# A change to a kernel

A Trainium2 kernel in raw Bass. Each change is traced through the code before it is run; then its result is given, and at the end why.

## The inputs

From the reference program:

~~~python
kernel_name = 'mk_prb_d2_jaxref_r8_400f1a'
~~~

The reference program's inputs, by name, type and shape:

~~~text
L0_attn_hidden_states: float32 [4, 512, 128]
L0_attn_w_q: float32 [1024, 128]
L0_attn_w_k: float32 [256, 128]
L0_attn_w_v: float32 [256, 128]
L0_attn_w_o: float32 [128, 1024]
L0_attn_w_kgen: float32 [3, 128]
L0_attn_b_kgen: float32 [3]
L0_attn_w_conv: float32 [128, 1, 3]
L0_attn_b_conv: float32 [128]
L0_ffn_ln1_w: float32 [128]
L0_ffn_ln1_b: float32 [128]
L0_ffn_w_qkv: float32 [128, 384]
L0_ffn_w_proj: float32 [128, 128]
L0_ffn_ln2_w: float32 [128]
L0_ffn_ln2_b: float32 [128]
L0_ffn_gate_w: float32 [128, 8]
L0_ffn_gate_b: float32 [8]
L0_ffn_w1: float32 [8, 128, 512]
L0_ffn_w2: float32 [8, 512, 128]
L1_attn_WQ: float32 [128, 128]
L1_attn_WK: float32 [128, 128]
L1_attn_WV: float32 [128, 128]
L1_ffn_W_fc: float32 [512, 128]
L1_ffn_W_proj: float32 [128, 512]
~~~

## The kernel

This version passes the check below. Parts that the changes do not touch are left out, as marked.

~~~python
from contextlib import ExitStack
import numpy as np
import concourse.bass as bass
from concourse import mybir
F32 = mybir.dt.float32
F32R = mybir.dt.float32r
BF16 = mybir.dt.bfloat16
ALU = mybir.AluOpType
ACT = mybir.ActivationFunctionType
AX_X = mybir.AxisListType.X
P = 128
BATCH, SEQ, D = 4, 512, 128
NT = BATCH * SEQ // P
QT = SEQ // P
KT = SEQ // P
GROUPS = 4
HG = 4
HDA = 64
CH = 64
NCH = SEQ // CH
HDB = 8
ITERS = BATCH * GROUPS
EXPERTS, FF = 8, 512
FB = FF // P
EPS = 1e-5
# ... lines 26 to 28 left out
C_ID, C_NEG, C_SELB, C_BD, C_SELL, C_CAUSAL, C_COL = 0, 128, 256, 384, 512, 640, 768
C_N = 768 + 24
def constant_columns():
# ... lines 32 to 45 left out
    c[:, k + 3] = -1.0 * ((r % 32 >= 8) & (r % 32 < 16))
    for j in range(HG):
# ... lines 48 to 53 stand in the diff
    ("SA", 0, 0), ("SA", 0, 1), ("SA", 1, 0), ("PB", 0, 0), ("SA", 1, 1), ("PB", 0, 1), ("SA", 2, 0), ("PB", 1, 0),
    ("SA", 2, 1), ("PB", 1, 1), ("SA", 3, 0), ("PB", 2, 0), ("SA", 3, 1), ("PB", 2, 1), ("PB", 3, 0), ("PB", 3, 1),
    ("qA", 0), ("L",), ("r",), ("cw",), ("mB",), ("qA", 1), ("TOT",), ("kA",), ("ct",),
    ("SB", 0, 0), ("SB", 1, 0), ("cf",), ("cfh",), ("SB", 2, 0), ("cfl",), ("SB", 3, 0), ("PA", 0, 0), ("PA", 0, 1),
    ("VB", 0), ("PA", 1, 0), ("SB", 0, 1), ("PA", 1, 1), ("SB", 1, 1), ("BC", 0, 0), ("SB", 2, 1), ("BC", 0, 1),
    ("SB", 3, 1), ("PA", 2, 0), ("VB", 1), ("BC", 1, 0), ("PA", 2, 1), ("BC", 1, 1), ("LB",), ("PA", 3, 0),
    ("PA", 3, 1), ("BC", 2, 0), ("VA", 0), ("BC", 2, 1), ("mA", 0), ("BC", 3, 0), ("BC", 3, 1), ("mA", 1), ("yB",),
    ("VA", 1), ("qkB",), ("yA",)]
FILLS = ("SA", "PB", "BC", "SB", "yA", "yB", "qA", "kA", "qkB", "PA", "mA")
NEXT = ("qA", "kA", "qkB", "PA", "mA")
PRO_STEPS = [u for u in STEPS if u[0] in NEXT]
EPI_STEPS = [u for u in STEPS if u[0] not in NEXT]
# ... lines 66 to 70 left out
class Ring:
    def __init__(self, section, it):
        self.order, first = {"prologue": (PROLOGUE, 0), "body": (BODY, N_PRO),
                             "epilogue": (EPILOGUE, N_PRO + N_BODY * (ITERS - 1))}[section]
        self.place = {u: first + n for n, u in enumerate(self.order)}
        self.it = it
        self.section = section
    def slot(self, use):
        return self.place[use] % SLOTS
    def before(self, use):
        n = self.order.index(use)
        return self.order[n - SLOTS] if n >= SLOTS else None
    def filled(self, use):
        n = self.place[use] + 1
        return self.it * N_BODY + n if self.section == "body" else n
def build(nc, x, w_q, w_k, w_v, w_o, w_kgen, b_kgen, w_conv, b_conv, ln1_w, ln1_b, w_qkv, w_proj,
          ln2_w, ln2_b, gate_w, gate_b, w1, w2, c_wq, c_wk, c_wv, w_fc, w_pj, consts, out):
    with ExitStack() as ctx:
        def sb(name, shape, dt=F32):
            return ctx.enter_context(nc.sbuf_tensor(name, shape, dt))
        def sem(name):
            return ctx.enter_context(nc.semaphore(name))
# ... lines 93 to 95 left out
        acc1 = sb("acc1", [P, NT, D])
        acc2 = sb("acc2", [P, NT, D])
        hT = sb("hT", [P, BATCH * SEQ])
# ... lines 99 to 106 left out
        v_all = sb("v_all", [P, NT, GROUPS, HDA])
        vb_all = sb("vb_all", [P, NT, GROUPS * HG, HDB])
        QA = sb("QA", [P, HG, SEQ], F32R)
        QS = sb("QS", [P, HG, SEQ], F32R)
        KAh = sb("KAh", [P, SEQ], F32R)
        KS = sb("KS", [P, SEQ], F32R)
        QB = sb("QB", [P, SEQ], F32R)
# ... lines 114 to 116 left out
        VA = sb("VA", [P, KT, HDA])
        VB = sb("VB", [P, KT, HG, 32])
# ... lines 119 to 121 left out
        maxB = sb("maxB", [P, QT, P], BF16)
        cr = sb("cr", [P, SEQ])
        cw = sb("cw", [P, SEQ])
        ct = sb("ct", [P, SEQ])
        cf = sb("cf", [P, SEQ])
        cfh = sb("cfh", [P, SEQ], F32R)
        cfl = sb("cfl", [P, SEQ], F32R)
        oB = sb("oB", [P, SEQ])
# ... lines 130 to 135 stand in the diff
        kgb = sb("kgb", [P, 3])
        gb = sb("gb", [P, EXPERTS])
        gw = sb("gw", [P, EXPERTS])
        c_w = sb("c_w", [P, 3, D])
        ps = ctx.enter_context(nc.psum_tensor("ps", [P, 8, 512], F32))
        ident = cst[:, C_ID:C_ID + P]
        def col(n):
            return cst[:, C_COL + n:C_COL + n + 1]
        eAf = eA[:].rearrange("p a b c -> p (a b c)")
        eBf = eB[:].rearrange("p a b c -> p (a b c)")
# ... lines 146 to 158 stand in the diff
        s_w = sem("weights_loaded")
        s_qkv = sem("qkv_loaded")
        s_col = sem("columns_loaded")
        s_wpj = sem("wproj_loaded")
        s_chain = sem("vector_chain")
# ... lines 164 to 171 stand in the diff
        s_xt = sem("xn_transposed")
        s_xtc = sem("xn_copied")
        s_ut = sem("ln1_transposed")
        s_utc = sem("ln1_copied")
        s_ctx = sem("context_ready")
        s_dyn = sem("gate_filled")
        s_z = sem("gate_argument")
        s_ez = sem("gate_exponential")
# ... lines 180 to 185 stand in the diff
        s_zl = sem("ln2_low")
        s_gl = sem("gate_logits_filled")
        s_hot = sem("one_hot_ready")
# ... lines 189 to 225 left out
        s_oA = sem("outA_copied")
# ... lines 227 to 230 left out
        s_acc = sem("outputs_added")
# ... lines 232 to 238 left out
        s_ya = sem("expert_out_added")
# ... lines 240 to 246 left out
        s_ltc = sem("L1_transposed_copied")
        s_lo = sem("L1_out_filled")
# ... lines 249 to 257 stand in the diff
        block = ctx.enter_context(nc.Block())
        w1f = eAf[:, 0:1024].rearrange("p (u f) -> p u f", u=2)
        w2f = eAf[:, 1024:2048].rearrange("p (u n d) -> p u n d", u=2, n=FB)
# ... lines 261 to 267 stand in the diff
        w1h = spr[:, 0:1024].rearrange("p (u f) -> p u f", u=2)
        w1l = spr[:, 1024:2048].rearrange("p (u f) -> p u f", u=2)
        hot = sb("hot", [P, EXPERTS, NT])
# ... lines 271 to 277 stand in the diff
        pC = eBf[:, 1024:3072].rearrange("p (q t) -> p q t", q=QT)
# ... lines 279 to 290 stand in the diff
        N_PSET = 5 + 3 + 2 * 3 * GROUPS
        @block.sync
        def _(sp):
            for b in range(BATCH):
                sp.dma_start(acc1[:, b * QT:(b + 1) * QT, :], x_v[:, b * QT:(b + 1) * QT, :]).then_inc(s_x, 16)
            sp.dma_start(raw[:, 0:8, :], w_q.rearrange("(n p) d -> p n d", p=P)).then_inc(s_w, 16)
            sp.dma_start(raw[:, 8:10, :], w_k.rearrange("(n p) d -> p n d", p=P)).then_inc(s_w, 16)
            sp.dma_start(raw[:, 10:12, :], w_v.rearrange("(n p) d -> p n d", p=P)).then_inc(s_w, 16)
            sp.dma_start(raw[:, 12:20, :], w_o.rearrange("o (n d) -> o n d", d=P)).then_inc(s_w, 16)
            sp.dma_start(raw[:, 20:24, :], w_fc.rearrange("(n p) d -> p n d", p=P)).then_inc(s_w, 16)
            sp.dma_start(raw[:, 24:28, :], w_pj.rearrange("o (n d) -> o n d", d=P)).then_inc(s_w, 16)
# ... lines 302 to 308 stand in the diff
            w2_p = w2.rearrange("(i u) (n p) d -> i u p n d", u=2, p=P)
            with sp.Fori(1, EXPERTS // 2) as i:
                for u in range(2):
                    sp.wait_ge(s_yf, i * 8 + (4 * u + 4))
# ... lines 313 to 319 stand in the diff
        def _(pool):
# ... lines 321 to 341 left out
            for k in range(2):
                src = qkv_raw[:, k * P:(k + 1) * P].rearrange("p (a e) -> p a e", e=HDB)
                for r in range(3):
                    dst = w2all[:, :, k, :].rearrange("p g (j m) -> p g j m", m=32)[:, :, :, 1 + HDB * r:1 + HDB * (r + 1)]
# ... lines 346 to 361 left out
            def body(it, nxt):
# ... lines 363 to 374 left out
                g.tensor_tensor(cr[:], cr[:], cw[:], ALU.mult).then_inc(s_c1, 1)
                if nxt:
                    pool.wait_ge(s_KAh, it + 2)
                    copy_wA((it + 2) % GROUPS)
# ... lines 379 to 382 left out
            copy_wB(0)
# ... lines 384 to 394 stand in the diff
            act.dma_start(cst[:], consts).then_inc(s_cst, 16)
# ... lines 396 to 401 left out
            act.dma_start(gw[:], gate_w).then_inc(s_col, 16)
# ... lines 403 to 413 stand in the diff
            act.wait_ge(s_wt, 2)
            s.copy(wqT[:, 2:4], ps[:, 1, :].rearrange("p (g h e) -> p g h e", g=2, h=HG)).then_inc(s_wtc, 1)
            act.wait_ge(s_wt, 3)
            s.copy(wkT[:], ps[:, 2, 0:256].rearrange("p (g e) -> p g e", g=GROUPS)).then_inc(s_wtc, 1)
            s.copy(wvT, ps[:, 2, 256:512]).then_inc(s_wtc, 1)
            for n in range(2):
                act.wait_ge(s_wt, 4 + n)
                s.copy(woT[:, 4 * n:4 * n + 4, :], ps[:, 3 + n, :].rearrange("p (n d) -> p n d", n=4)).then_inc(s_wtc, 1)
            act.wait_ge(s_wt, 6)
            s.copy(wfcT[:], ps[:, 5, :]).then_inc(s_wtc, 1)
            act.wait_ge(s_wt, 7)
            s.copy(wpjT[:], ps[:, 6, :].rearrange("p (n d) -> p n d", n=4)).then_inc(s_wtc, 1)
            act.wait_ge(s_wt, 8)
# ... lines 427 to 434 stand in the diff
                s.activation(uT[:, b * SEQ:(b + 1) * SEQ], ps[:, 4 + b, :], ACT.Identity, scale=cols[:, 4:5],
# ... lines 436 to 446 stand in the diff
                return ps[:, 2 * r:2 * r + 2, :]
            def reciprocal(dst, src, count, bias, out_sem):
                s.activation(dst, src, ACT.Ln, bias=bias).then_inc(s_ln, 1)
                act.wait_ge(s_ln, count)
                s.activation(dst, dst, ACT.Exp, scale=-1.0).then_inc(out_sem, 1)
            def steps(which, it, ring):
                for use in which:
                    kind = use[0]
                    if kind in FILLS and kind not in ("PB", "PA", "BC", "yA", "yB"):
                        t = tile(ring, use)
                        act.wait_ge(ring_full, ring.filled(use))
                    if kind == "SA":
                        _, j, h = use
                        s.activation(eA[:, j, 2 * h:2 * h + 2, :], t, ACT.Exp, scale=SCALE_A).then_inc(s_eA, 1)
                    elif kind == "SB":
                        _, j, h = use
                        s.activation(eB[:, j, :, :], t, ACT.Exp, scale=SCALE_B).then_inc(s_eB, 1)
                    elif kind == "r":
                        act.wait_ge(s_L, it + 1)
                        reciprocal(cr[:], ps[:, 6, :], it * 3 + 1, 0.0, s_r)
                    elif kind == "ct":
                        act.wait_ge(s_tot, it + 1)
                        reciprocal(ct[:], ps[:, 6, :], it * 3 + 2, col(20), s_rt)
                    elif kind == "LB":
                        act.wait_ge(s_lb, it + 1)
                        reciprocal(rB[:], ps[:, 7, :], it * 3 + 3, 0.0, s_rB)
                    elif kind == "cfh":
                        act.wait_ge(s_cf, it + 1)
                        s.copy(cfh[:], cf[:]).then_inc(s_cfh, 1)
                    elif kind == "VB" and use[1] == 1:
                        act.wait_ge(s_otb, it + 1)
                        s.copy(oB[:], ps[:, 7, :]).then_inc(s_oB, 1)
                    elif kind == "VA":
                        act.wait_ge(s_ota, it * 2 + (use[1] + 1))
                        s.copy(oA[:, use[1], :], ps[:, 6, :]).then_inc(s_oA, 1)
                    elif kind == "qA":
                        s.copy(QS[:, 2 * use[1]:2 * use[1] + 2, :], t).then_inc(s_QS, 1)
                    elif kind == "kA":
                        s.copy(KAh[:], t[:, 0, :]).then_inc(s_KAh, 1)
                    elif kind == "mA":
                        s.copy(QS[64:96, 2 * use[1]:2 * use[1] + 2, :], t[64:96]).then_inc(s_shA, 1)
                    elif kind == "qkB":
                        s.copy(HB[:], t).then_inc(s_HB, 1)
            s.sem_inc(s_oB, 1)
# ... lines 491 to 508 stand in the diff
                for u in range(2):
                    act.wait_ge(s_m1[u], i * 16 + 16)
                    act.wait_ge(s_yf, i * 8 + (4 * u + 4))
                    s.copy(w1h[:, u, :], w1f[:, u, :]).then_inc(s_mh, 1)
                    for tb in range(BATCH):
                        t = 4 * u + tb
                        act.wait_ge(s_yf, i * 8 + (t + 7))
                        for h in range(2):
                            act.wait_ge(s_hf, i * 16 + (2 * t + h + 1))
                            s.activation(hid[:, t % 2, 2 * h:2 * h + 2, :], ps[:, 2 * h:2 * h + 2, :],
                                         ACT.Gelu_apprx_tanh).then_inc(s_hr, 1)
            deviation(3)
            for b in range(BATCH):
                act.wait_ge(s_yt, b + 1)
                s.copy(ynT[:, b * SEQ:(b + 1) * SEQ], ps[:, b, :]).then_inc(s_ytc, 1)
# ... lines 524 to 539 stand in the diff
        @block.tensor
        def _(pe):
            t = nc.tensor
            pe.wait_ge(s_cst, 16)
# ... lines 544 to 549 left out
            def transposed(src, bank, n):
# ... lines 551 to 582 stand in the diff
                    sema = {"SA": s_eA, "PA": s_maxA, "PB": s_maxB, "BC": s_wts}[kind]
                    return sema, it * 8 + (2 * use[1] + use[2] + 1 + 8 * (kind == "PA"))
# ... lines 585 to 588 left out
                return {"kA": (s_KS, it + 2), "qkB": (s_QB, it + 2), "yB": (s_acc, it * 2 + 3),
                        "yA": (s_acc, it * 2 + 4)}[kind]
            def open_tile(ring, use, it):
                last = ring.before(use)
# ... lines 593 to 599 stand in the diff
                        pe.wait_ge(s_shA, it * 2 + 2)
                    if n == 1:
                        pe.wait_ge(s_QB, it + 1)
                    else:
                        pe.wait_ge(s_acc, it * 2 + (1 + n // 2))
                r = ring.slot(use)
                return ps[:, 2 * r:2 * r + 2, :]
            def negated_rows(dst, src, q):
                return t.matmul(dst[:, q * P:(q + 1) * P], src, neg_bf[:], start=True, stop=True)
            def steps(which, it, ring):
                g_idx = it % GROUPS
                for use in which:
# ... lines 612 to 614 left out
                    if kind == "SA":
                        _, j, h = use
# ... lines 617 to 619 left out
                        for q in range(2):
                            kt = 2 * h + q
                            t.matmul(tile[:, q, :], KAh[:, kt * P:(kt + 1) * P], QA[:, j, :], start=True, stop=False)
                            mm = t.matmul(tile[:, q, :], KS[0:96, kt * P:(kt + 1) * P], QS[0:96, j, :], start=False, stop=True)
                    elif kind == "PB":
                        _, j, h = use
# ... lines 626 to 629 left out
                        for q in range(2):
                            k = 2 * h + q
                            mm = t.matmul(tile[:, q, :], QB[:, k * P:(k + 1) * P], KBj[:, j, :], start=True, stop=True)
# ... lines 633 to 691 left out
                    elif kind == "qA":
# ... lines 693 to 695 left out
                        for q in range(2):
                            mm = t.matmul(tile[:, q, :], wA[:, 2 * p + q].rearrange("p c e -> p (c e)"),
                                          hT[:, bass.ds((it + 1) // GROUPS * SEQ, SEQ)], start=True, stop=True)
                    elif kind == "kA":
                        mm = t.matmul(tile[:, 0, :], wA[:, HG].rearrange("p c e -> p (c e)"),
                                      hT[:, bass.ds((it + 1) // GROUPS * SEQ, SEQ)], start=True, stop=True)
                    elif kind == "qkB":
                        pe.wait_ge(s_wB, it + 2)
                        for k in range(2):
                            mm = t.matmul(tile[:, k, :], wB[:, k, :], uT[:, bass.ds((it + 1) // GROUPS * SEQ, SEQ)],
                                          start=True, stop=True)
                    elif kind == "PA":
                        _, j, h = use
# ... lines 709 to 711 left out
                        for q in range(2):
                            k = 2 * h + q
                            mm = t.matmul(tile[:, q, :], QA[:, j, k * P:(k + 1) * P], KAh[:], start=True, stop=True)
                    elif kind == "mA":
                        p = use[1]
                        pe.wait_ge(s_maxA, it * 8 + (4 * p + 12))
                        for j in range(2):
                            for q in range(QT):
                                mm = negated_rows(tile[:, j, :], maxA[:, q, 2 * p + j, :], q)
                    elif kind == "yB":
                        pe.wait_ge(s_yB, it + 1)
                        for q in range(QT):
                            mm = t.matmul(tile[:, 0, q * P:(q + 1) * P], oB[:, q * P:(q + 1) * P],
                                          wpP[:, bass.ds(g_idx, 1), :].rearrange("p n d -> p (n d)"), start=True, stop=True)
                    elif kind == "yA":
                        pe.wait_ge(s_oA, it * 2 + 4)
                        for q in range(QT):
                            for p in range(2):
                                mm = t.matmul(tile[:, 0, q * P:(q + 1) * P], oA[:, p, q * P:(q + 1) * P],
                                              woT[:, bass.ds(g_idx * 2 + p, 1), :].rearrange("p n d -> p (n d)"),
                                              start=(p == 0), stop=(p == 1))
# ... lines 733 to 751 stand in the diff
                def outputs(n):
                    u, tb = n // BATCH, n % BATCH
# ... lines 754 to 759 stand in the diff
                                          w2f[:, u, f, :], start=(f == 0), stop=(f == FB - 1))
                    mm.then_inc(s_yf, 1)
                for n in range(8):
                    u, tb = n // BATCH, n % BATCH
# ... lines 764 to 766 left out
                    for h in range(2):
                        pe.wait_ge(s_hr, i * 16 + (2 * n + h + 1))
                        for q in range(2):
                            f = 2 * h + q
                            for k, (w, z) in enumerate(((w1h, zH), (w1l, zH), (w1h, zL))):
                                mm = t.matmul(ps[:, f, :], w[:, u, f * P:(f + 1) * P], z[:, tb * SEQ:(tb + 1) * SEQ],
                                              start=(k == 0), stop=(k == 2))
                        mm.then_inc(s_hf, 1)
# ... lines 775 to 782 stand in the diff
                for q in range(4):
                    k = 4 * n + q
                    m = t.matmul(ps[:, 4 + n, P * q:P * q + P], ynT[:, k * P:(k + 1) * P], c_w[:, 2, :], start=True, stop=True)
                m.then_inc(s_vv, 1)
# ... lines 787 to 793 stand in the diff
                for f in range(FB):
                    mm = t.matmul(ps[:, 2 + f, :], wfcT[:, f * P:(f + 1) * P], rhs, start=True, stop=True)
                    if f % 2:
# ... lines 797 to 806 stand in the diff
                                      start=(f == 0), stop=(f == FB - 1))
                mm.then_inc(s_fy, 1)
                n = 0
                for q in range(QT):
                    pe.wait_ge(s_le, b * 4 + (q + 1))
                    for k in range(q + 1):
                        mm = t.transpose(ps[:, 2 + n // 4, (n % 4) * P:(n % 4 + 1) * P], pC[:, q, k * P:(k + 1) * P], ident)
                        n += 1
                mm.then_inc(s_lt, 1)
                pe.wait_ge(s_ltc, b * 2 + 2)
# ... lines 817 to 823 stand in the diff
        @block.vector
        def _(dve):
            v = nc.vector
            chain = [0]
            def link(ins):
# ... lines 829 to 851 stand in the diff
            link(v.tensor_scalar(cacc, xnT, cols[:, 1:2], None, ALU.mult))
            link(v.scalar_tensor_tensor(cacc[:, :, 1:SEQ], xnT[:, :, 0:SEQ - 1], cols[:, 0:1], cacc[:, :, 1:SEQ],
                                        ALU.mult, ALU.add))
            link(v.scalar_tensor_tensor(cacc[:, :, 0:SEQ - 1], xnT[:, :, 1:SEQ], cols[:, 2:3], cacc[:, :, 0:SEQ - 1],
# ... lines 856 to 862 stand in the diff
            link(v.reciprocal(dyn, dyn))
            link(v.tensor_reduce(small[:, GATE:GATE + BATCH], dyn, AX_X, ALU.add))
            link(v.tensor_scalar(small[:, GATE:GATE + BATCH], small[:, GATE:GATE + BATCH], 1.0 / 3.0, None, ALU.mult))
            for b in range(BATCH):
                v.tensor_scalar(hT[:, b * SEQ:(b + 1) * SEQ], cacc[:, b, :], cols[:, 3:4],
                                small[:, GATE + b:GATE + b + 1], ALU.add, ALU.mult).then_inc(s_h, 1)
            v.sem_inc(s_acc, 1)
            v.sem_inc(s_acc, 1)
# ... lines 871 to 873 left out
            def steps(which, it, ring):
                for use in which:
# ... lines 876 to 880 left out
                    if kind == "PB":
                        _, j, h = use
                        v.tensor_reduce(maxB[:, 2 * h:2 * h + 2, 32 * j:32 * j + 1], t, AX_X, ALU.max).then_inc(s_maxB, 1)
                    elif kind == "PA":
                        _, j, h = use
                        v.tensor_reduce(maxA[:, 2 * h:2 * h + 2, j, 64:64 + NCH],
                                        t.rearrange("p q (c k) -> p q c k", c=NCH), AX_X, ALU.max).then_inc(s_maxA, 1)
                    elif kind == "BC":
                        _, j, h = use
# ... lines 890 to 913 left out
                    elif kind == "qkB":
                        dve.wait_ge(s_HB, it + 2)
                        v.scalar_tensor_tensor(KB[:], HB[:, 1, :].bitcast(F32), col(2), t[:, 1, :], ALU.mult,
                                               ALU.add).then_inc(s_KB, 1)
                        v.scalar_tensor_tensor(QB[:], HB[:, 0, :].bitcast(F32), col(1), t[:, 0, :], ALU.mult,
                                               ALU.add).then_inc(s_QB, 1)
                    elif kind == "LB":
                        dve.wait_ge(s_rB, it + 2)
                        v.tensor_tensor(oB[:], oB[:], rB[:], ALU.mult).then_inc(s_yB, 1)
                    elif kind in ("yA", "yB"):
                        acc = acc1 if kind == "yA" else acc2
                        a = acc[:, bass.ds((it // GROUPS) * QT, QT), :]
                        dve.wait_ge(s_acc, it * 2 + (2 if kind == "yA" else 1))
                        v.tensor_tensor(a, a, t[:, 0, :].rearrange("p (q d) -> p q d", q=QT), ALU.add).then_inc(s_acc, 1)
# ... lines 928 to 939 stand in the diff
            link(v.tensor_reduce(small[:, 0:NT], lg[:], AX_X, ALU.max))
            per_expert = small[:, 0:NT].unsqueeze(2).broadcast_to([P, NT, EXPERTS])
            link(v.tensor_tensor(lge[:], lg[:], per_expert, ALU.is_equal))
            link(v.tensor_tensor(lge[:], lge[:], cst[:, C_COL + 12:C_COL + 12 + EXPERTS].unsqueeze(1)
                                 .broadcast_to([P, NT, EXPERTS]), ALU.mult))
            link(v.tensor_reduce(small[:, 0:NT], lge[:], AX_X, ALU.max))
            v.tensor_tensor(hot[:].rearrange("p e n -> p n e"), lge[:], per_expert, ALU.is_equal).then_inc(s_hot, 1)
            dve.wait_ge(s_hot, 1)
            for _ in range(15):
                v.sem_inc(s_ya, 1)
            with dve.Fori(0, EXPERTS // 2) as i:
# ... lines 951 to 954 left out
                for n in range(2 * BATCH):
# ... lines 956 to 959 left out
                    dve.wait_ge(s_ya, i * 32 + (4 * n + 16))
                    for q in range(QT):
                        k = tb * QT + q
                        v.scalar_tensor_tensor(acc1[:, k, :], ps[:, 4 + tb, q * P:(q + 1) * P],
# ... lines 964 to 978 stand in the diff
                    dg = sc[:, q * P:(q + 1) * P]
                    v.tensor_tensor(dg, dg, cst[:, C_CAUSAL:C_CAUSAL + P], ALU.add).then_inc(s_lm, 1)
                    dve.wait_ge(s_lm, b * 8 + (2 * q + 1))
# ... lines 982 to 1016 stand in the diff
        'L1_attn_WQ', 'L1_attn_WK', 'L1_attn_WV', 'L1_ffn_W_fc', 'L1_ffn_W_proj']
# ... lines 1018 to 1035 left out
~~~

## The check

Each version is built for the chip and then run in the instruction-level simulator with its race detector on. The run must end, and the outputs must be finite and agree with the reference within bounds. A version can fail by a data race, a semaphore race, a deadlock, NaN or inf, wrong values, a read of memory that it has not written, or a refusal by the build. The simulator fills memory that was never written with NaN and refuses most reads of bytes that still belong to an earlier tile. The race detector takes semaphore waits and drains, with what follows from them, as order. Queue order serves between TensorE's matmuls and transposes, except in the row-tile case below; on another engine it does not order a compute instruction's write after an earlier compute instruction's read, whatever the distance. It also counts as data races, when nothing orders them, two engines on one PSUM bank and 32-partition quadrant, reads included; two matmuls from different row tiles of one tiling mode into one bank and quadrant; and two Pool instructions in which different Q7 cores both read or both write the same 16 partitions, the cores being counted from each operand's start partition. A wait on an engine's compute instruction covers its earlier compute instructions. Most reads of SBUF or PSUM bytes last written under another tensor's name are refused, padding included.

## Change 1, to the kernel above

~~~diff
--- before.py
+++ after.py
@@ -48,6 +48,9 @@
         c[:, k + 4 + j] = r // 32 == j
         c[:, k + 8 + j] = r == 32 * j
     c[:, k + 20] = 1e-9
+    c[:, k + 21] = EPS
+    c[:, k + 22] = -1.0
+    c[:, k + 23] = 0.2
     c[:, k + 12:k + 12 + EXPERTS] = EXPERTS - np.arange(EXPERTS)
     return c
 STEPS = [
@@ -130,6 +133,7 @@
         rB = sb("rB", [P, SEQ])
         oA = sb("oA", [P, 2, SEQ])
         small = sb("small", [P, 160])
+        stat = sb("stat", [P, NT, 6])
         wfcT = sb("wfcT", [P, FF])
         wpjT = sb("wpjT", [P, FB, D])
         cols = sb("cols", [P, 16])
@@ -146,13 +150,11 @@
         raw = eBf[:, 0:28 * P].rearrange("p (n d) -> p n d", d=D)
         qkv_raw = eBf[:, 28 * P:31 * P]
         kg_raw = eBf[0:3, 31 * P:32 * P]
-        xc = eAf[:, 0:2048].rearrange("p (n d) -> p n d", d=D)
-        sq = eAf[:, 2048:4096].rearrange("p (n d) -> p n d", d=D)
         xnT = eAf[:, 4096:6144].rearrange("p (b s) -> p b s", b=BATCH)
         wvT = eAf[:, 6144:6400]
         kgT = eAf[:, 6400:6403]
+        un = eAf[:, 2048:4096].rearrange("p (n d) -> p n d", d=D)
         ctxb = eAf[:, 6528:7040].rearrange("p (b m) -> p b m", b=BATCH)
-        un = sq
         cacc = eAf[:, 0:2048].rearrange("p (b s) -> p b s", b=BATCH)
         s_cst = sem("constants_loaded")
         s_x = sem("x_loaded")
@@ -164,8 +166,7 @@
         s_pset = sem("gpsimd_constants")
         s_wt = sem("weights_transposed")
         s_wtc = sem("weights_copied")
-        s_cen = sem("centred")
-        s_sqd = sem("squared")
+        s_stat = sem("statistics")
         s_var = sem("variance")
         s_std = sem("deviation")
         s_nrm = sem("normalised")
@@ -180,6 +181,8 @@
         s_h = sem("conv_ready")
         s_v = sem("values_filled")
         s_vc = sem("values_copied")
+        s_va = sem("valuesA_filled")
+        s_vac = sem("valuesA_copied")
         s_zt = sem("ln2_transposed")
         s_ztc = sem("ln2_copied")
         s_zh = sem("ln2_high")
@@ -249,9 +252,13 @@
         s_loa = sem("L1_out_added")
         s_fh = sem("ffn_hidden_filled")
         s_fr = sem("ffn_relu_ready")
+        s_yc = sem("ffn_out_copied")
+        s_cnt = sem("spikes_counted")
+        s_hit = sem("spikes_of_step")
+        s_hit5 = sem("spike_rate")
+        s_lr = sem("L1_reciprocal")
         s_fs = sem("ffn_square_ready")
         s_fy = sem("ffn_out_filled")
-        s_ff = sem("ffn_bank_free")
         s_sp = sem("spike_step")
         s_fin = sem("batch_finished")
         s_out = sem("stored")
@@ -261,7 +268,6 @@
         hid = eAf[:, 2048:6144].rearrange("p (u n t) -> p u n t", u=2, n=FB)
         zn = eBf[:, 0:2048].rearrange("p (n d) -> p n d", d=D)
         zT = eBf[:, 2048:4096]
-        zsq = hT[:].rearrange("p (n d) -> p n d", d=D)
         zH = QA[:].rearrange("p a b -> p (a b)")
         zL = KBj[:].rearrange("p a b -> p (a b)")
         spr = spread[:].rearrange("p a b -> p (a b)")
@@ -271,7 +277,6 @@
         lg = sb("lg", [P, NT, EXPERTS])
         lge = sb("lge", [P, NT, EXPERTS])
         yn = eAf[:, 0:2048].rearrange("p (n d) -> p n d", d=D)
-        ynsq = eAf[:, 2048:4096].rearrange("p (n d) -> p n d", d=D)
         ynT = eAf[:, 4096:6144]
         vC = eAf[:, 6144:8192].rearrange("p (n d) -> p n d", d=D)
         qkC = eBf[:, 0:1024].rearrange("p (u t) -> p u t", u=2)
@@ -279,12 +284,12 @@
         pT = hT[:, 0:1280].rearrange("p (n t) -> p n t", n=10)
         fr = uT[:].rearrange("p (n t) -> p n t", n=FB)
         lif = v_all[:].rearrange("p a b c -> p (a b c)")
-        t3 = vb_all[:].rearrange("p a b c -> p (a b c)")
-        MEAN, VAR, STD, RSTD, CTX, DYN, GATE = 16, 32, 48, 64, 80, 96, 128
-        def per_tile(c):
-            return small[:, c:c + NT].unsqueeze(2).broadcast_to([P, NT, D])
+        MEAN, VAR, STD, RSTD, CTX, DYN, GATE, DIF = 16, 32, 48, 64, 80, 96, 128, 144
         def score_c(q):
             return ps[:, (5, 7, 0, 1)[q], 0:P * (q + 1)]
+        neg = [lif[:, 512 * n:512 * n + 512] for n in range(5)]
+        tmp, ysp, cnt = (lif[:, 512 * n:512 * n + 512] for n in range(5, 8))
+        hit = vb_all[:].rearrange("p a b c -> p (a b c)")[:, 0:512]
         x_v = x.rearrange("b (n p) d -> p (b n) d", p=P)
         out_v = out.rearrange("b (n p) d -> b p n d", p=P)
         N_COLS = 12
@@ -302,7 +307,7 @@
             sp.dma_start(kg_raw, w_kgen).then_inc(s_w, 16)
             for u in range(2):
                 if u == 0:
-                    sp.wait_ge(s_acc, 2 * ITERS + 2)
+                    sp.wait_ge(s_oA, 2 * ITERS + 1)
                 sp.dma_start(w1f[:, u, :], w1[u]).then_inc(s_m1[u], 16)
                 sp.dma_start(w2f[:, u], w2[u].rearrange("(n p) d -> p n d", p=P)).then_inc(s_m2[u], 16)
             w1_p = w1.rearrange("(i u) d f -> i u d f", u=2)
@@ -313,7 +318,7 @@
                     sp.dma_start(w1f[:, u, :], w1_p[i, u]).then_inc(s_m1[u], 16)
                     sp.dma_start(w2f[:, u], w2_p[i, u]).then_inc(s_m2[u], 16)
             with sp.Fori(0, BATCH) as b:
-                sp.wait_ge(s_fin, b + 2)
+                sp.wait_ge(s_fin, b + 1)
                 sp.dma_start(out_v[b], acc1[:, bass.ds(b * QT, QT), :]).then_inc(s_out, 16)
             sp.wait_ge(s_out, 16 * BATCH)
         @block.gpsimd
@@ -384,11 +389,30 @@
             pool.wait_ge(s_KAh, 1)
             copy_wA(1)
             keys_b(1)
-            pool.wait_ge(s_vc, 12)
+            pool.wait_ge(s_vc, 4)
+            pool.wait_ge(s_vac, 8)
             with g.Fori(0, ITERS - 1) as it:
                 body(it, True)
             body(ITERS - 1, False)
             pool.wait_ge(s_wpj, 16 * HG)
+            pool.wait_ge(s_acc, 2 * ITERS + 2)
+            g.tensor_tensor(acc1[:], acc1[:], acc2[:], ALU.add).then_inc(s_ya, 1)
+            with g.Fori(0, BATCH) as b:
+                for n in range(5):
+                    pool.wait_ge(s_sp, b * 9 + (2 * n + 10))
+                    if n == 0:
+                        g.tensor_tensor(cnt, neg[n], col(22).broadcast_to([P, SEQ]), ALU.is_lt).then_inc(s_cnt, 1)
+                    else:
+                        pool.wait_ge(s_cnt, b * 5 + (n + 5))
+                        g.tensor_tensor(hit, neg[n], col(22).broadcast_to([P, SEQ]), ALU.is_lt).then_inc(s_hit, 1)
+                        pool.wait_ge(s_hit, b * 4 + n)
+                        g.tensor_tensor(cnt, cnt, hit, ALU.add).then_inc(s_cnt, 1)
+                pool.wait_ge(s_cnt, b * 5 + 10)
+                g.tensor_tensor(hit, cnt, col(23).broadcast_to([P, SEQ]), ALU.mult).then_inc(s_hit5, 1)
+                pool.wait_ge(s_hit5, b + 1)
+                pool.wait_ge(s_loa, b * 4 + 8)
+                a = acc1[:, bass.ds(b * QT, QT), :]
+                g.tensor_tensor(a, a, hit.rearrange("p (q d) -> p q d", q=QT), ALU.add).then_inc(s_fin, 1)
         @block.scalar
         def _(act):
             s = nc.scalar
@@ -403,11 +427,9 @@
             for n, a in enumerate((c_wq, c_wk, c_wv)):
                 act.dma_start(c_w[:, n, :], a).then_inc(s_col, 16)
             def deviation(n):
-                src, dst = ((xc, sq), (xc, sq), (zn, zsq), (yn, ynsq))[n]
-                act.wait_ge(s_cen, n + 1)
-                s.activation(dst, src, ACT.Square).then_inc(s_sqd, 1)
                 act.wait_ge(s_var, n + 1)
-                s.activation(small[:, STD:STD + NT], small[:, VAR:VAR + NT], ACT.Sqrt).then_inc(s_std, 1)
+                s.activation(small[:, STD:STD + NT], small[:, VAR:VAR + NT], ACT.Sqrt, bias=col(21)).then_inc(s_std, 1)
+            act.wait_ge(s_cst, 16)
             deviation(0)
             act.wait_ge(s_wt, 1)
             s.copy(wqT[:, 0:2], ps[:, 0, :].rearrange("p (g h e) -> p g h e", g=2, h=HG)).then_inc(s_wtc, 1)
@@ -427,8 +449,9 @@
             s.copy(kgT, ps[:, 7, 0:3]).then_inc(s_wtc, 1)
             for b in range(BATCH):
                 act.wait_ge(s_xt, b + 1)
-                s.copy(xnT[:, b, :], ps[:, b, :]).then_inc(s_xtc, 1)
+                s.activation(xnT[:, b, :], ps[:, b, :], ACT.Copy, accum_out=small[:, CTX + b:CTX + b + 1]).then_inc(s_xtc, 1)
             deviation(1)
+            s.preload_act_table_set("natural_log_exp_and_others")
             act.wait_ge(s_col, 16 * N_COLS)
             for b in range(BATCH):
                 act.wait_ge(s_ut, b + 1)
@@ -436,11 +459,8 @@
                              bias=cols[:, 5:6]).then_inc(s_utc, 1)
             act.wait_ge(s_z, 1)
             s.activation(small[:, DYN:DYN + 12], small[:, DYN:DYN + 12], ACT.Exp, scale=-1.0).then_inc(s_ez, 1)
-            for n in range(8):
+            for n in range(4):
                 act.wait_ge(s_v, n + 1)
-                s.copy(v_all[:, 2 * n:2 * n + 2], ps[:, n, :].rearrange("p (t g e) -> p t g e", t=2, g=GROUPS)).then_inc(s_vc, 1)
-            for n in range(4):
-                act.wait_ge(s_v, 9 + n)
                 s.copy(vb_all[:, 4 * n:4 * n + 4].rearrange("p t h e -> p (t h e)"), ps[:, n, :]).then_inc(s_vc, 1)
             def tile(ring, use):
                 r = ring.slot(use)
@@ -491,18 +511,24 @@
             s.sem_inc(s_oA, 1)
             s.sem_inc(s_oA, 1)
             s.sem_inc(s_rB, 1)
-            s.preload_act_table_set("natural_log_exp_and_others")
-            steps(PRO_STEPS, -1, Ring("prologue", 0))
+            n = 0
+            for use in PRO_STEPS:
+                steps([use], -1, Ring("prologue", 0))
+                if use[0] == "PA":
+                    act.wait_ge(s_va, n + 1)
+                    s.copy(v_all[:, 2 * n:2 * n + 2], ps[:, 6 + n % 2, :].rearrange("p (t g e) -> p t g e", t=2, g=GROUPS)).then_inc(s_vac, 1)
+                    n += 1
             with act.Fori(0, ITERS - 1) as it:
                 steps(STEPS, it, Ring("body", it))
             steps(EPI_STEPS, ITERS - 1, Ring("epilogue", ITERS - 1))
             deviation(2)
+            s.preload_act_table(ACT.Gelu_apprx_tanh)
             for b in range(BATCH):
                 act.wait_ge(s_zt, b + 1)
                 s.activation(zT[:, b * SEQ:(b + 1) * SEQ], ps[:, b, :], ACT.Identity, scale=cols[:, 6:7],
                              bias=cols[:, 7:8]).then_inc(s_ztc, 1)
-            act.wait_ge(s_ztc, BATCH)
-            s.copy(zH, zT).then_inc(s_zh, 1)
+                act.wait_ge(s_ztc, b + 1)
+                s.copy(zH[:, b * SEQ:(b + 1) * SEQ], zT[:, b * SEQ:(b + 1) * SEQ]).then_inc(s_zh, 1)
             s.sem_inc(s_hr, 1)
             s.sem_inc(s_hr, 1)
             with act.Fori(0, EXPERTS // 2) as i:
@@ -524,16 +550,23 @@
             for n in range(4):
                 act.wait_ge(s_vv, n + 1)
                 s.copy(vC[:, 4 * n:4 * n + 4, :], ps[:, 4 + n, :].rearrange("p (n d) -> p n d", n=4)).then_inc(s_vvc, 1)
+            s.preload_act_table(ACT.Exp)
             with act.Fori(0, BATCH) as b:
                 act.wait_ge(s_lq, b + 1)
                 s.copy(qkC, ps[:, 0:2, :]).then_inc(s_lqc, 1)
                 for f in range(2):
                     act.wait_ge(s_fh, b * 2 + (f + 1))
                     s.activation(fr[:, 2 * f:2 * f + 2, :], ps[:, 2 + 2 * f:4 + 2 * f, :], ACT.Relu).then_inc(s_fr, 1)
+                for f in range(2):
+                    act.wait_ge(s_fr, b * 2 + (f + 1))
+                    s.activation(fr[:, 2 * f:2 * f + 2, :], fr[:, 2 * f:2 * f + 2, :], ACT.Square).then_inc(s_fs, 1)
                 for q in range(QT):
                     act.wait_ge(s_lx, b * 4 + (q + 1))
                     s.activation(pC[:, q, 0:P * (q + 1)], score_c(q), ACT.Exp, scale=SCALE_C, bias=small[:, q:q + 1],
                                  accum_out=small[:, 4 + q:5 + q]).then_inc(s_le, 1)
+                act.wait_ge(s_fy, b + 1)
+                act.wait_ge(s_sp, b * 9 + 9)
+                s.copy(ysp, ps[:, 6, :]).then_inc(s_yc, 1)
                 act.wait_ge(s_lt, b + 1)
                 s.copy(pT[:, 0:8, :], ps[:, 2:4, :].rearrange("p b (n t) -> p (b n) t", n=4)).then_inc(s_ltc, 1)
                 s.copy(pT[:, 8:10, :], ps[:, 4, 0:256].rearrange("p (n t) -> p n t", n=2)).then_inc(s_ltc, 1)
@@ -551,32 +584,32 @@
                 for q in range(4):
                     m = t.transpose(ps[:, bank, q * P:(q + 1) * P], src[:, 4 * n + q, :], ident)
                 return m
-            pe.wait_ge(s_nrm, 1)
             pe.wait_ge(s_wtc, 9)
             for n in range(4):
+                pe.wait_ge(s_nrm, 4 * n + 4)
                 transposed(acc2, n, n).then_inc(s_xt, 1)
-            pe.wait_ge(s_nrm, 2)
             for n in range(4):
+                pe.wait_ge(s_nrm, NT + 4 * n + 4)
                 transposed(un, 4 + n, n).then_inc(s_ut, 1)
-            pe.wait_ge(s_xtc, BATCH)
-            pe.wait_ge(s_ctx, 1)
-            for b in range(BATCH):
-                m = t.matmul(ps[:, 0, 3 * b:3 * b + 3], ctxb[:, b, :], kgT, start=True, stop=True)
-            m.then_inc(s_dyn, 1)
-            pe.wait_ge(s_h, BATCH)
-            pe.wait_ge(s_utc, BATCH)
-            for n in range(8):
-                for q in range(2):
-                    k = 2 * n + q
-                    m = t.matmul(ps[:, n, 256 * q:256 * q + 256], hT[:, k * P:(k + 1) * P], wvT, start=True, stop=True)
-                m.then_inc(s_v, 1)
             for n in range(4):
-                pe.wait_ge(s_vc, n + 1)
+                pe.wait_ge(s_xtc, n + 1)
+                pe.wait_ge(s_utc, n + 1)
                 for q in range(4):
                     k = 4 * n + q
                     m = t.matmul(ps[:, n, P * q:P * q + P], uT[:, k * P:(k + 1) * P], qkv_raw[:, 256:384],
                                  start=True, stop=True)
                 m.then_inc(s_v, 1)
+            pe.wait_ge(s_ctx, 1)
+            for b in range(BATCH):
+                m = t.matmul(ps[:, 4, 3 * b:3 * b + 3], ctxb[:, b, :], kgT, start=True, stop=True)
+            m.then_inc(s_dyn, 1)
+            def values_a_all(n):
+                if n >= 2:
+                    pe.wait_ge(s_vac, n - 1)
+                for q in range(2):
+                    k = 2 * n + q
+                    m = t.matmul(ps[:, 6 + n % 2, 256 * q:256 * q + 256], hT[:, k * P:(k + 1) * P], wvT, start=True, stop=True)
+                m.then_inc(s_va, 1)
             def consumed(use, it):
                 kind = use[0]
                 if kind in ("SA", "PA", "PB", "BC"):
@@ -593,7 +626,7 @@
                 if last is not None:
                     pe.wait_ge(*consumed(last, it))
                 elif ring.section == "prologue":
-                    pe.wait_ge(s_vc, 12)
+                    pe.wait_ge(s_vc, 4)
                 else:
                     n = ring.order.index(use)
                     if n == 0:
@@ -733,19 +766,31 @@
                     if kind in FILLS:
                         mm.then_inc(ring_full, 1)
             pe.wait_ge(s_pset, N_PSET)
-            steps(PRO_STEPS, -1, Ring("prologue", 0))
+            pe.wait_ge(s_z, 1)
+            pe.wait_ge(s_h, BATCH)
+            n = 0
+            for use in PRO_STEPS:
+                steps([use], -1, Ring("prologue", 0))
+                if use[0] == "PA":
+                    values_a_all(n)
+                    n += 1
+            pe.wait_ge(s_vac, 8)
             pe.wait_ge(s_wpj, 16 * HG)
             with pe.Fori(0, ITERS - 1) as it:
                 steps(STEPS, it, Ring("body", it))
             steps(EPI_STEPS, ITERS - 1, Ring("epilogue", ITERS - 1))
-            pe.wait_ge(s_nrm, 3)
             for n in range(4):
+                pe.wait_ge(s_nrm, 2 * NT + 4 * n + 4)
+                if n == 0:
+                    pe.wait_ge(s_acc, 2 * ITERS + 2)
                 transposed(zn, n, n).then_inc(s_zt, 1)
-            pe.wait_ge(s_ztc, BATCH)
             for n in range(NT):
+                if n % QT == 0:
+                    pe.wait_ge(s_ztc, n // QT + 1)
                 m = t.matmul(ps[:, 4, 8 * n:8 * n + 8], zT[:, n * P:(n + 1) * P], gw[:], start=True, stop=True)
             m.then_inc(s_gl, 1)
-            pe.wait_ge(s_hot, 1)
+            pe.wait_ge(s_zh, BATCH)
+            pe.wait_ge(s_zl, BATCH)
             for _ in range(8):
                 t.sem_inc(s_yf, 1)
             with pe.Fori(0, EXPERTS // 2) as i:
@@ -754,6 +799,8 @@
                     pe.wait_ge(s_ya, i * 32 + (4 * n + 4))
                     pe.wait_ge(s_hr, i * 16 + (2 * n + 4))
                     pe.wait_ge(s_m2[u], i * 16 + 16)
+                    if n == 0:
+                        pe.wait_ge(s_hot, 1)
                     for q in range(QT):
                         for f in range(FB):
                             mm = t.matmul(ps[:, 4 + tb, q * P:(q + 1) * P], hid[:, n % 2, f, q * P:(q + 1) * P],
@@ -775,8 +822,8 @@
                     if n:
                         outputs(n - 1)
                 outputs(7)
-            pe.wait_ge(s_nrm, 4)
             for n in range(4):
+                pe.wait_ge(s_nrm, 3 * NT + 4 * n + 4)
                 transposed(yn, n, n).then_inc(s_yt, 1)
             pe.wait_ge(s_ytc, BATCH)
             for n in range(4):
@@ -787,7 +834,6 @@
             pe.wait_ge(s_vvc, 4)
             with pe.Fori(0, BATCH) as b:
                 rhs = ynT[:, bass.ds(b * SEQ, SEQ)]
-                pe.wait_ge(s_fin, b + 1)
                 for k in range(2):
                     mm = t.matmul(ps[:, k, :], c_w[:, k, :], rhs, start=True, stop=True)
                 mm.then_inc(s_lq, 1)
@@ -797,10 +843,12 @@
                         mm.then_inc(s_fh, 1)
                 pe.wait_ge(s_lqc, b + 1)
                 pe.wait_ge(s_fr, b * 2 + 2)
+                pe.wait_ge(s_loa, b * 4 + 4)
                 for q in range(QT):
                     t.matmul(score_c(q), qkC[:, 0, q * P:(q + 1) * P], qkC[:, 1, 0:P * (q + 1)], start=True,
                              stop=True).then_inc(s_ls, 1)
                 pe.wait_ge(s_fs, b * 2 + 2)
+                pe.wait_ge(s_yc, b + 1)
                 for q in range(QT):
                     for f in range(FB):
                         mm = t.matmul(ps[:, 6, q * P:(q + 1) * P], fr[:, f, q * P:(q + 1) * P], wpjT[:, f, :],
@@ -817,7 +865,7 @@
                 n = 0
                 for q in range(QT):
                     for k in range(q + 1):
-                        mm = t.matmul(ps[:, 5, q * P:(q + 1) * P], pT[:, n, :],
+                        mm = t.matmul(ps[:, 7, q * P:(q + 1) * P], pT[:, n, :],
                                       vC[:, bass.ds(b * QT + k, 1), :].rearrange("p n d -> p (n d)"), start=(k == 0), stop=(k == q))
                         n += 1
                 mm.then_inc(s_lo, 1)
@@ -829,23 +877,28 @@
                 chain[0] += 1
                 ins.then_inc(s_chain, 1)
                 dve.wait_ge(s_chain, chain[0])
-            def layer_norm(n, src, xc, sq, dst):
-                link(v.tensor_reduce(small[:, 0:NT], src, AX_X, ALU.add))
-                link(v.tensor_scalar(small[:, MEAN:MEAN + NT], small[:, 0:NT], 1.0 / D, None, ALU.mult))
-                v.tensor_tensor(xc, src, per_tile(MEAN), ALU.subtract).then_inc(s_cen, 1)
-                dve.wait_ge(s_sqd, n + 1)
-                link(v.tensor_reduce(small[:, 0:NT], sq, AX_X, ALU.add))
-                v.tensor_scalar(small[:, VAR:VAR + NT], small[:, 0:NT], 1.0 / D, EPS, ALU.mult, ALU.add).then_inc(s_var, 1)
+            def layer_norm(n, src, dst):
+                for k in range(NT):
+                    v.bn_stats(stat[:, k, :], src[:, k, :]).then_inc(s_stat, 1)
+                dve.wait_ge(s_stat, NT * (n + 1))
+                mean, dif, var = small[:, MEAN:MEAN + NT], small[:, DIF:DIF + NT], small[:, VAR:VAR + NT]
+                v.tensor_tensor(mean, stat[:, :, 1], stat[:, :, 4], ALU.add).then_inc(s_chain, 1)
+                v.tensor_tensor(dif, stat[:, :, 1], stat[:, :, 4], ALU.subtract).then_inc(s_chain, 1)
+                chain[0] += 2
+                link(v.tensor_tensor(var, stat[:, :, 2], stat[:, :, 5], ALU.add))
+                link(v.scalar_tensor_tensor(dif, dif, 0.25, dif, ALU.mult, ALU.mult))
+                v.scalar_tensor_tensor(var, var, 1.0 / D, dif, ALU.mult, ALU.add).then_inc(s_var, 1)
+                link(v.tensor_scalar(mean, mean, 0.5, None, ALU.mult))
                 dve.wait_ge(s_std, n + 1)
                 link(v.reciprocal(small[:, RSTD:RSTD + NT], small[:, STD:STD + NT]))
-                dve.wait_ge(s_cen, n + 1)
-                v.tensor_tensor(dst, xc, per_tile(RSTD), ALU.mult).then_inc(s_nrm, 1)
-                dve.wait_ge(s_nrm, n + 1)
+                for k in range(NT):
+                    v.tensor_scalar(dst[:, k, :], src[:, k, :], small[:, MEAN + k:MEAN + k + 1],
+                                    small[:, RSTD + k:RSTD + k + 1], ALU.subtract, ALU.mult).then_inc(s_nrm, 1)
             dve.wait_ge(s_x, 16 * BATCH)
-            layer_norm(0, acc1[:], xc, sq, acc2[:])
-            layer_norm(1, acc2[:], xc, sq, un)
+            layer_norm(0, acc1, acc2)
+            dve.wait_ge(s_nrm, NT)
+            layer_norm(1, acc2, un)
             dve.wait_ge(s_xtc, BATCH)
-            link(v.tensor_reduce(small[:, CTX:CTX + BATCH], xnT, AX_X, ALU.add))
             v.tensor_scalar(ctxb, small[:, CTX:CTX + BATCH].unsqueeze(2).broadcast_to([P, BATCH, P]), 1.0 / SEQ, None,
                             ALU.mult).then_inc(s_ctx, 1)
             dve.wait_ge(s_col, 16 * N_COLS)
@@ -856,7 +909,7 @@
                                         ALU.mult, ALU.add))
             dve.wait_ge(s_dyn, 1)
             dyn = small[:, DYN:DYN + 12].rearrange("p (b k) -> p b k", k=3)
-            v.tensor_tensor(dyn, ps[:, 0, 0:12].rearrange("p (b k) -> p b k", k=3),
+            v.tensor_tensor(dyn, ps[:, 4, 0:12].rearrange("p (b k) -> p b k", k=3),
                             kgb[:].unsqueeze(1).broadcast_to([P, BATCH, 3]), ALU.add).then_inc(s_z, 1)
             dve.wait_ge(s_ez, 1)
             link(v.tensor_scalar(dyn, dyn, 1.0, None, ALU.add))
@@ -928,12 +981,14 @@
             steps(PRO_STEPS, -1, Ring("prologue", 0))
             with dve.Fori(0, ITERS - 1) as it:
                 steps(STEPS, it, Ring("body", it))
-            steps(EPI_STEPS, ITERS - 1, Ring("epilogue", ITERS - 1))
-            dve.wait_ge(s_acc, 2 * ITERS + 2)
-            layer_norm(2, acc2[:], zn, zsq, zn)
-            v.tensor_tensor(acc1[:], acc1[:], acc2[:], ALU.add).then_inc(s_ya, 1)
-            dve.wait_ge(s_zh, 1)
-            v.tensor_tensor(zL, zT, zH.bitcast(F32), ALU.subtract).then_inc(s_zl, 1)
+            steps(EPI_STEPS[:-1], ITERS - 1, Ring("epilogue", ITERS - 1))
+            dve.wait_ge(s_acc, 2 * ITERS + 1)
+            layer_norm(2, acc2, zn)
+            steps(EPI_STEPS[-1:], ITERS - 1, Ring("epilogue", ITERS - 1))
+            for b in range(BATCH):
+                dve.wait_ge(s_zh, b + 1)
+                at = slice(b * SEQ, (b + 1) * SEQ)
+                v.tensor_tensor(zL[:, at], zT[:, at], zH[:, at].bitcast(F32), ALU.subtract).then_inc(s_zl, 1)
             dve.wait_ge(s_gl, 1)
             link(v.tensor_tensor(lg[:], ps[:, 4, 0:NT * EXPERTS].rearrange("p (n e) -> p n e", n=NT),
                                  gb[:].unsqueeze(1).broadcast_to([P, NT, EXPERTS]), ALU.add))
@@ -964,15 +1019,16 @@
                                                hot[:, bass.ds(i * 2 + u, 1), k:k + 1].rearrange("p e n -> p (e n)"),
                                                acc1[:, k, :], ALU.mult, ALU.add).then_inc(s_ya, 1)
             dve.wait_ge(s_ya, 16 + 4 * BATCH * EXPERTS)
-            layer_norm(3, acc1[:], yn, ynsq, yn)
-            v.sem_inc(s_fin, 1)
+            layer_norm(3, acc1, yn)
+            for _ in range(4):
+                v.sem_inc(s_loa, 1)
+            for _ in range(9):
+                v.sem_inc(s_sp, 1)
+            for _ in range(5):
+                v.sem_inc(s_cnt, 1)
+            v.sem_inc(s_yc, 1)
             LX, LL = 0, 4
-            mem, tmp, spk, cnt = (lif[:, 512 * n:512 * n + 512] for n in range(4))
             with dve.Fori(0, BATCH) as b:
-                for f in range(2):
-                    dve.wait_ge(s_fr, b * 2 + (f + 1))
-                    h = fr[:, 2 * f:2 * f + 2, :]
-                    v.tensor_tensor(h, h, h, ALU.mult).then_inc(s_fs, 1)
                 for q in range(QT):
                     dve.wait_ge(s_ls, b * 4 + (q + 1))
                     sc = score_c(q)
@@ -982,35 +1038,22 @@
                     v.tensor_reduce(small[:, 8 + q:9 + q], sc, AX_X, ALU.max).then_inc(s_lm, 1)
                     dve.wait_ge(s_lm, b * 8 + (2 * q + 2))
                     v.tensor_scalar(small[:, LX + q:LX + q + 1], small[:, 8 + q:9 + q], -SCALE_C, None, ALU.mult).then_inc(s_lx, 1)
-                dve.wait_ge(s_fy, b + 1)
-                y = ps[:, 6, :]
-                seq = [0]
-                LIF_OPS = 3 + 4 * 4
-                def spike(ins):
-                    seq[0] += 1
-                    ins.then_inc(s_sp, 1)
-                    dve.wait_ge(s_sp, b * LIF_OPS + seq[0])
-                spike(v.tensor_copy(mem, y))
-                spike(v.tensor_scalar(spk, mem, 1.0, None, ALU.is_gt))
-                spike(v.tensor_copy(cnt, spk))
-                for _ in range(4):
-                    spike(v.scalar_tensor_tensor(tmp, mem, 0.9, y, ALU.mult, ALU.add))
-                    spike(v.tensor_tensor(mem, tmp, spk, ALU.subtract))
-                    spike(v.tensor_scalar(spk, mem, 1.0, None, ALU.is_gt))
-                    spike(v.tensor_tensor(cnt, cnt, spk, ALU.add))
+                dve.wait_ge(s_yc, b + 2)
+                dve.wait_ge(s_cnt, b * 5 + 5)
+                v.tensor_scalar(neg[0], ysp, -1.0, None, ALU.mult).then_inc(s_sp, 1)
+                for n in range(1, 5):
+                    dve.wait_ge(s_sp, b * 9 + (2 * n - 1 + 9))
+                    v.scalar_tensor_tensor(tmp, neg[n - 1], 0.9, ysp, ALU.mult, ALU.subtract).then_inc(s_sp, 1)
+                    dve.wait_ge(s_sp, b * 9 + (2 * n + 9))
+                    v.scalar_tensor_tensor(neg[n], neg[n - 1], -1.0, tmp, ALU.is_lt, ALU.add).then_inc(s_sp, 1)
                 dve.wait_ge(s_le, b * 4 + 4)
-                v.reciprocal(small[:, 12:16], small[:, LL:LL + 4]).then_inc(s_loa, 1)
-                dve.wait_ge(s_loa, b * 6 + 1)
-                a = acc1[:, bass.ds(b * QT, QT), :]
-                v.scalar_tensor_tensor(a, cnt.rearrange("p (q d) -> p q d", q=QT), 0.2, a, ALU.mult, ALU.add).then_inc(s_loa, 1)
-                dve.wait_ge(s_loa, b * 6 + 2)
+                v.reciprocal(small[:, 12:16], small[:, LL:LL + 4]).then_inc(s_lr, 1)
+                dve.wait_ge(s_lr, b + 1)
                 dve.wait_ge(s_lo, b + 1)
                 for q in range(QT):
                     a = acc1[:, bass.ds(b * QT + q, 1), :].rearrange("p n d -> p (n d)")
-                    ins = v.scalar_tensor_tensor(a, ps[:, 5, q * P:(q + 1) * P], small[:, 12 + q:13 + q], a, ALU.mult, ALU.add)
-                    ins.then_inc(s_fin if q == QT - 1 else s_loa, 1)
-                dve.wait_ge(s_loa, b * 6 + 5)
-                v.tensor_copy(small[:, 140:141], small[:, 12:13]).then_inc(s_loa, 1)
+                    v.scalar_tensor_tensor(a, ps[:, 7, q * P:(q + 1) * P], small[:, 12 + q:13 + q], a, ALU.mult,
+                                           ALU.add).then_inc(s_loa, 1)
 _INS = ['L0_attn_hidden_states', 'L0_attn_w_q', 'L0_attn_w_k', 'L0_attn_w_v', 'L0_attn_w_o', 'L0_attn_w_kgen',
         'L0_attn_b_kgen', 'L0_attn_w_conv', 'L0_attn_b_conv', 'L0_ffn_ln1_w', 'L0_ffn_ln1_b', 'L0_ffn_w_qkv',
         'L0_ffn_w_proj', 'L0_ffn_ln2_w', 'L0_ffn_ln2_b', 'L0_ffn_gate_w', 'L0_ffn_gate_b', 'L0_ffn_w1', 'L0_ffn_w2',
~~~

### Trace

1. Hunks in order.
- Constants: columns 21 to 23 hold EPS, -1 and 0.2. `stat` [P,16,6] is added; `xc`, `sq`, `zsq`, `ynsq` go; `un` keeps eAf 2048:4096.
- Semaphores added: s_stat, s_va, s_vac, s_yc, s_cnt, s_hit, s_hit5, s_lr. Removed: s_cen, s_sqd, s_ff. `neg`, `tmp`, `ysp`, `cnt` lie in v_all, `hit` in vb_all, DIF at 144.
- SP: the first expert load waits s_oA 33; the store waits s_fin b+1.
- Pool: adds acc2 into acc1 (s_ya), counts spikes, makes the last add (s_fin).
- Scalar: Sqrt with bias, accumulated sum for CTX, value copies in the prologue, zH per batch, Square, `ysp`.
- PE: waits per group, values in banks 6 and 7, dyn in bank 4, L1 output in bank 7.
- Vector: bn_stats norm, norm 2 ahead of the last yA, new LIF form.

2. Norm arithmetic. A row of 128 splits into two halves of 64. Mean is half of `stat[1]+stat[4]`; variance is `(stat[2]+stat[5])/128 + 0.25*dif*dif`. EPS enters as the bias of Sqrt, and `act.wait_ge(s_cst, 16)` precedes it. DIF ends at 144+16 = 160, the width of `small`. The two unlinked chain increments are counted by `chain[0] += 2`, and the next link waits for three. Closed.

3. Is `mean` rewritten while the previous norm reads it? `dve.wait_ge(s_nrm, NT)` separates norms 0 and 1; later norms follow many waits on later Vector instructions. `var` is rewritten only after the s_std wait. Closed.

4. Front banks. Value matmul n writes bank n after s_xtc n+1, which covers the copy out of that bank. By then all of s_utc is waited, so banks 4 to 7 are free. Dyn takes bank 4; Vector's read increments s_z, and PE waits s_z before the prologue. Banks 6 and 7: n=2 waits s_vac 1, n=7 waits s_vac 6, each the copy two earlier. There are eight PA steps and eight groups. Scalar and PE walk PRO_STEPS in one order, so no cycle. `pe.wait_ge(s_vac, 8)` precedes the body.

5. Early expert load. s_oA is primed with 2 and gains 2 per iteration: 32 after fifteen, 33 after VA 0 of the last. w1f and w2f cover eAf 0:2048, which is head 0. Does VA 0 read only heads 0 and 1? The VA matmuls are left out; the schedule puts it after BC 1,1, which fits, and nothing printed shows a later reader of head 0.

6. Norm 2 before the last yA. EPI_STEPS[-1] is yA. s_acc is primed with 2; the last yB makes 33, the last yA 34, so the wait on 33 covers acc2. Scalar does nothing at yA, so deviation(2) can run. PE fills yA without needing norm 2, and waits s_acc 34 before it transposes into banks 0 to 3. Closed.

7. zH and zL per batch: PE waits s_zh 4 and s_zl 4. The s_hot wait moves into `outputs` at n == 0, before banks 4 upward are written, and s_hot follows the logits' read of bank 4. Closed for the banks.

8. s_ya. Previously Vector made the acc1 add and the fifteen priming increments. Now Pool does:
`pool.wait_ge(s_acc, 2 * ITERS + 2)`
`g.tensor_tensor(acc1[:], acc1[:], acc2[:], ALU.add).then_inc(s_ya, 1)`
and Vector still does `for _ in range(15): v.sem_inc(s_ya, 1)` after s_hot. Is there an order between Pool's one and Vector's fifteen? Vector, after its last yA, waits on s_zh, s_gl, the chain and s_hot, none of which Pool increments. Pool waits on s_acc only. They are unordered.

9. Who waits? Vector: `dve.wait_ge(s_ya, i * 32 + (4 * n + 16))` at i=0, n=0 needs 16 = 15+1, all there are, so the acc1 data is ordered. PE: `pe.wait_ge(s_ya, i * 32 + (4 * n + 4))` needs 4, 8, 12, 16 for n = 0 to 3. On the printed lines alone, the 4 could be met by four of Vector's, or by Pool's one and three of Vector's. Does some earlier PE wait force Pool's add first? The printed ones are s_nrm, s_acc 34, s_ztc, s_zh, s_zl, s_hot, s_hr and s_m2; none comes from Pool's add. PE gets no wait of 16 until n=3. So, on the printed lines alone, at n=0, 1 and 2 different increments of two engines could meet the wait, which is likely what the check calls a semaphore race. Numbers stay right, since banks 4 to 6 are free.

10. The other semaphores with two incrementers. s_cnt: Vector primes 5, Pool adds. Pool's first increment waits s_sp 10, made by `neg[0]`, which Vector issues after `dve.wait_ge(s_cnt, b * 5 + 5)`; ordered. s_yc: Vector primes 1, Scalar adds after s_fy; PE makes s_fy only after s_yc 1, so only the priming one can meet that wait. Ordered, unlike s_ya.

11. LIF counts. s_sp is primed with 9 and gains 9 per batch: `neg[0]` makes 10, `neg[4]` 18, matching Pool's 2n+10. Scalar rewrites `ysp` for batch 1 at 18, after its last reader. `neg[0]` of batch 1 waits s_cnt 10, after Pool's last count. `hit` is rewritten after s_cnt 11, a later Pool instruction than the s_fin add. The negated recurrence gives `-(0.9*mem + y) + spike`, the old one with sign flipped. s_fin b+1 follows s_loa 4b+8.

12. L1 banks. Scores in bank 7 wait s_loa 4b+4, so the previous output has been read. Bank 6 waits s_yc b+1. Banks 0 and 1 of the next batch follow s_le; 2 to 4 follow s_ltc. `small[12:16]` is rewritten after s_ls, which follows s_loa. Closed.

13. Pool operands are SBUF fp32 from partition 0, so each core keeps its own partitions; Pool does not touch PSUM. `accum_out` on Copy and `preload_act_table` rest on the builder; no printed line refuses them.

14. Weighing. Data order, banks and progress close wherever lines are printed. What remains is s_ya: Pool's increment and Vector's fifteen are unordered, and on the printed lines alone PE's wait for 4 can likely be met by either mixture on every schedule. The forecast is a semaphore race on outputs_added's expert counterpart, `expert_out_added`; doubt remains over how strictly the detector reads mixed increments.

Verdict before the run: it fails with a semaphore race (chance of passing: 27 in 100).

### Result

The version was refused by the build.

~~~text
AssertionError: tensor_tensor on nc.gpsimd: is_lt with in0 dt.float32, in1 dt.float32 and out dt.float32 has no Pool-engine datapath: with a floating-point out the Pool engine runs only pow, or add, subtract and mult on floating-point inputs (neuron-cc: NCC_IBIR766 "the Pool engine only supports pow/add/subtract/mult for float TensorTensor", or NCC_IXCG966 / NCC_IXCG083 when in0 is a 32- or 64-bit integer); use nc.vector.tensor_tensor
  line 1076, in kernel: build(nc, *args)
  line 324, in build: @block.gpsimd
  line 404, in _: g.tensor_tensor(cnt, neg[n], col(22).broadcast_to([P, SEQ]), ALU.is_lt).then_inc(s_cnt, 1)
~~~

## Trying a fix

The build refuses `g.tensor_tensor(cnt, neg[n], col(22).broadcast_to([P, SEQ]), ALU.is_lt)`: in a `tensor_tensor` the Pool engine has no `is_lt` with an fp32 output, only pow, or add, subtract and mult on floating-point inputs. Change 1 moved the spike comparison there. The `hit` line for n from 1 to 4 makes the same slip. Step 13 of the trace checked operands and partitions, not the operation. The repair compares on Vector and leaves Pool the sums. `v_all` is full with eight blocks of 512, so each `neg[n]` becomes its flag in place, after `neg[4]` (s_sp b*9+18) has ended every read. Pool then adds four times, so s_cnt gains 4, not 5. The s_ya order that step 8 found missing is supplied by one Vector wait before its fifteen increments.

~~~diff
--- before.py
+++ after.py
@@ -399,14 +399,9 @@
             g.tensor_tensor(acc1[:], acc1[:], acc2[:], ALU.add).then_inc(s_ya, 1)
             with g.Fori(0, BATCH) as b:
-                for n in range(5):
-                    pool.wait_ge(s_sp, b * 9 + (2 * n + 10))
-                    if n == 0:
-                        g.tensor_tensor(cnt, neg[n], col(22).broadcast_to([P, SEQ]), ALU.is_lt).then_inc(s_cnt, 1)
-                    else:
-                        pool.wait_ge(s_cnt, b * 5 + (n + 5))
-                        g.tensor_tensor(hit, neg[n], col(22).broadcast_to([P, SEQ]), ALU.is_lt).then_inc(s_hit, 1)
-                        pool.wait_ge(s_hit, b * 4 + n)
-                        g.tensor_tensor(cnt, cnt, hit, ALU.add).then_inc(s_cnt, 1)
-                pool.wait_ge(s_cnt, b * 5 + 10)
+                for n in range(1, 5):
+                    pool.wait_ge(s_hit, b * 5 + (n + 1))
+                    pool.wait_ge(s_cnt, b * 4 + (n + 3))
+                    g.tensor_tensor(cnt, neg[0] if n == 1 else cnt, neg[n], ALU.add).then_inc(s_cnt, 1)
+                pool.wait_ge(s_cnt, b * 4 + 8)
                 g.tensor_tensor(hit, cnt, col(23).broadcast_to([P, SEQ]), ALU.mult).then_inc(s_hit5, 1)
                 pool.wait_ge(s_hit5, b + 1)
@@ -1001,4 +996,5 @@
             v.tensor_tensor(hot[:].rearrange("p e n -> p n e"), lge[:], per_expert, ALU.is_equal).then_inc(s_hot, 1)
             dve.wait_ge(s_hot, 1)
+            dve.wait_ge(s_ya, 1)
             for _ in range(15):
                 v.sem_inc(s_ya, 1)
@@ -1025,5 +1021,5 @@
             for _ in range(9):
                 v.sem_inc(s_sp, 1)
-            for _ in range(5):
+            for _ in range(4):
                 v.sem_inc(s_cnt, 1)
             v.sem_inc(s_yc, 1)
@@ -1040,5 +1036,5 @@
                     v.tensor_scalar(small[:, LX + q:LX + q + 1], small[:, 8 + q:9 + q], -SCALE_C, None, ALU.mult).then_inc(s_lx, 1)
                 dve.wait_ge(s_yc, b + 2)
-                dve.wait_ge(s_cnt, b * 5 + 5)
+                dve.wait_ge(s_cnt, b * 4 + 4)
                 v.tensor_scalar(neg[0], ysp, -1.0, None, ALU.mult).then_inc(s_sp, 1)
                 for n in range(1, 5):
@@ -1047,4 +1043,7 @@
                     dve.wait_ge(s_sp, b * 9 + (2 * n + 9))
                     v.scalar_tensor_tensor(neg[n], neg[n - 1], -1.0, tmp, ALU.is_lt, ALU.add).then_inc(s_sp, 1)
+                dve.wait_ge(s_sp, b * 9 + 18)
+                for n in range(5):
+                    v.tensor_scalar(neg[n], neg[n], -1.0, None, ALU.is_lt).then_inc(s_hit, 1)
                 dve.wait_ge(s_le, b * 4 + 4)
                 v.reciprocal(small[:, 12:16], small[:, LL:LL + 4]).then_inc(s_lr, 1)
~~~

Pool keeps only fp32 add and mult. s_hit gains 5 and s_cnt 4 per batch; the next `neg[0]` waits for the last count, after every flag was read. Pool's s_ya increment now precedes Vector's fifteen, and Pool waits only on s_acc there, so no cycle arises. The remaining risk lies in what the refusal hid: `accum_out` on Copy, the table preloads, `bn_stats`, and orders that rest on left-out lines. That keeps the chance moderate. Chance of passing: 60 in 100.

The patched version passed the check.

The run confirms the move of the comparisons to Vector; the patched version was not run on a chip. The patch cures the fault but gives up overlap: Pool's counting now waits for all five states. Free blocks of `vb_all` could hold separate flags. The need for `dve.wait_ge(s_ya, 1)` is unproven. "Pool waits only on s_acc there" is false: `pool.wait_ge(s_wpj, 16 * HG)` stands just above.

## Why change 1 failed

The deciding rule comes from the message's list of what Pool runs in a `tensor_tensor`: a comparison with a floating-point output is not on it, wherever its operands lie. Before the change the comparison was Vector's `v.tensor_scalar(spk, mem, 1.0, None, ALU.is_gt)`, so the limit on Pool did not apply to it. In the patched version Pool keeps `ALU.add` and `ALU.mult`, both allowed, and column 22 has no reader left among the printed lines.

On a chip. The build refuses this version, so no program exists and nothing reaches a chip.

The trace in hindsight. Step 13 went wrong. It checked that "Pool operands are SBUF fp32 from partition 0" and that Pool avoids PSUM, but not whether Pool can run the op. Step 11 worked out the negated recurrence without asking which engine could do the comparison. Step 8's "Pool waits on s_acc only" leaves out the wait on `s_wpj` just above.

Steps 9 and 14, building on the missing order that step 8 found, forecast a semaphore race on `s_ya`. The build refused the version before any race could be looked for, so its result neither bears that out nor refutes it. The patched version puts Vector's fifteen increments after Pool's one, and no printed run leaves that wait out. Step 14's "on every schedule" claimed more than the trace had shown.

To carry over. When elementwise work moves from Vector to Pool, check each ALU op with its dtypes against what Pool runs, not only memory and partitions: by the message, a `tensor_tensor` with floating-point output there is limited to pow, or add, subtract and mult on floating-point inputs.
